# A change to a kernel

A Trainium2 kernel in Tile for eight cores. Each change is traced through the code before it is run; then its result is given, and at the end why.

## The inputs

From the reference program:

~~~python
kernel_name = 'mk_seq_postln_d1_jaxref_r8_8682ca'
_drawn_inputs = setup_float32
def setup_float32(seed: int=0):
    np.random.seed(seed)
    _w = jnp.asarray
    def _L0_attn_setup():
        import jax, jax.numpy as jnp
        import numpy as np
        import math
        B, T, E = (1, 256, 128)
        H = 16
        D = E // H
        L = 64
        key = jax.random.key(0)
        ks = jax.random.split(key, 7)
        s = lambda fan: 1.0 / math.sqrt(fan)
        return {'hidden_states': jax.random.normal(ks[0], (B, T, E), dtype=jnp.float32), 'Wq': jax.random.normal(ks[1], (E, E), dtype=jnp.float32) * s(E), 'Wk_down': jax.random.normal(ks[2], (L, E), dtype=jnp.float32) * s(E), 'Wv_down': jax.random.normal(ks[3], (L, E), dtype=jnp.float32) * s(E), 'q_to_latent': jax.random.normal(ks[4], (H, D, L), dtype=jnp.float32) * s(D), 'v_up': jax.random.normal(ks[5], (H, L, D), dtype=jnp.float32) * s(L), 'Wout': jax.random.normal(ks[6], (E, E), dtype=jnp.float32) * s(E)}
    _L0_attn_in = _L0_attn_setup()
    def _L0_ffn_setup():
        import jax, jax.numpy as jnp
        import numpy as np
        B, S, D = (4, 256, 128)
        E, H, TOP_K = (8, 256, 2)
        key = jax.random.key(0)
        k_x, k_g, k_w1, k_w2, k_w3 = jax.random.split(key, 5)
        s_d = 1.0 / np.sqrt(D)
        s_h = 1.0 / np.sqrt(H)
        return {'x': jax.random.normal(k_x, (B, S, D), dtype=jnp.float32), 'w_gate': jax.random.normal(k_g, (D, E), dtype=jnp.float32) * s_d, 'w1': jax.random.normal(k_w1, (E, D, H), dtype=jnp.float32) * s_d, 'w3': jax.random.normal(k_w3, (E, D, H), dtype=jnp.float32) * s_d, 'w2': jax.random.normal(k_w2, (E, H, D), dtype=jnp.float32) * s_h}
    _L0_ffn_in = _L0_ffn_setup()
    _d = {'L0_attn_hidden_states': _L0_attn_in['hidden_states'], 'L0_attn_Wq': _L0_attn_in['Wq'], 'L0_attn_Wk_down': _L0_attn_in['Wk_down'], 'L0_attn_Wv_down': _L0_attn_in['Wv_down'], 'L0_attn_q_to_latent': _L0_attn_in['q_to_latent'], 'L0_attn_v_up': _L0_attn_in['v_up'], 'L0_attn_Wout': _L0_attn_in['Wout'], 'L0_ffn_w_gate': _L0_ffn_in['w_gate'], 'L0_ffn_w1': _L0_ffn_in['w1'], 'L0_ffn_w3': _L0_ffn_in['w3'], 'L0_ffn_w2': _L0_ffn_in['w2']}
    _x0 = _d['L0_attn_hidden_states']
    _d['L0_attn_hidden_states'] = jax.random.normal(jax.random.fold_in(jax.random.key(0), 1), (16, 512, 128), dtype=_x0.dtype)
    del _x0
    return _d
def setup_float32(seed=0):
    import zlib
    import numpy as np
    out = dict(_drawn_inputs(seed))
    spreads = {}
    factors = {}
    for name, (base, spread) in spreads.items():
        noise = np.random.default_rng([zlib.crc32(name.encode()), seed]).standard_normal(out[name].shape)
        drawn = base * np.exp(spread * noise) if base else spread * noise
        out[name] = jnp.asarray(drawn.astype(out[name].dtype))
    for name, factor in factors.items():
        out[name] = (out[name] * factor).astype(out[name].dtype)
    return out
def setup_inputs():
    return {k: jnp.asarray(v).astype(jnp.bfloat16) for k, v in setup_float32(0).items()}
~~~

## The kernel

This version passes the check below.

~~~python
import concourse.bass as bass
import concourse.tile as tile
from concourse import mybir
BF = mybir.dt.bfloat16
F32 = mybir.dt.float32
ACT = mybir.ActivationFunctionType
ALU = mybir.AluOpType
GROUPS = [list(range(8))]
NB = 2
T = 512
H = 16
NE = 8
def input_shard_spec():
    return {"L0_attn_hidden_states": (("core_a", "core_b", "hbm"), None, None)}
def kernel(tc, ins, outs):
    nc = tc.nc
    hs = ins["L0_attn_hidden_states"]
    out = outs[0]
    with (
        tc.sbuf_pool(name="const", bufs=1) as cp,
        tc.sbuf_pool(name="work", bufs=3) as wp,
        tc.psum_pool(name="big", bufs=3) as bp,
        tc.psum_pool(name="acc", bufs=1) as ap,
        tc.manual_schedule(engines={mybir.EngineType.PE, mybir.EngineType.DVE, mybir.EngineType.Activation}),
    ):
        warm = cp.tile([128, 512], BF, name="warm")
        nc.vector.memset(warm[:], 0.0)
        wact = cp.tile([128, 1], F32, name="wact")
        nc.scalar.activation(wact[:], warm[:, 0:1], ACT.Exp)
        identb = cp.tile([128, 128], BF, name="identb")
        nc.gpsimd.memset(identb[:], 1.0)
        nc.gpsimd.affine_select(identb[:], identb[:], pattern=[[-1, 128]], compare_op=ALU.is_equal, fill=0.0, base=0, channel_multiplier=1)
        q2l = cp.tile([128, 64], BF, name="q2l")
        nc.sync.dma_start(out=q2l[:], in_=ins["L0_attn_q_to_latent"].rearrange("h d l -> (h d) l"))
        x = [cp.tile([128, 4, 128], BF, name=f"x{b}") for b in range(NB)]
        nc.sync.dma_start(out=x[0][:], in_=hs[0].rearrange("(p j) e -> p j e", j=4))
        wkd = cp.tile([64, 128], BF, name="wkd")
        nc.sync.dma_start(out=wkd[:], in_=ins["L0_attn_Wk_down"][:, :])
        wq = cp.tile([128, 128], BF, name="wq")
        nc.sync.dma_start(out=wq[:], in_=ins["L0_attn_Wq"][:, :])
        wvd = cp.tile([64, 128], BF, name="wvd")
        nc.sync.dma_start(out=wvd[:], in_=ins["L0_attn_Wv_down"][:, :])
        vup = cp.tile([64, 16, 8], BF, name="vup")
        nc.sync.dma_start(out=vup[:], in_=ins["L0_attn_v_up"].rearrange("h l d -> l h d"))
        nc.sync.dma_start(out=x[1][:], in_=hs[1].rearrange("(p j) e -> p j e", j=4))
        wout = cp.tile([128, 128], BF, name="wout")
        nc.sync.dma_start(out=wout[:], in_=ins["L0_attn_Wout"][:, :])
        wgb = cp.tile([128, 8], BF, name="wgb")
        nc.sync.dma_start(out=wgb[:], in_=ins["L0_ffn_w_gate"][:, :])
        w1 = cp.tile([128, NE, 256], BF, name="w1")
        nc.sync.dma_start(out=w1[:], in_=ins["L0_ffn_w1"].rearrange("e d h -> d e h"))
        w3 = cp.tile([128, NE, 256], BF, name="w3")
        nc.sync.dma_start(out=w3[:], in_=ins["L0_ffn_w3"].rearrange("e d h -> d e h"))
        w2 = cp.tile([128, NE, 2, 128], BF, name="w2")
        nc.sync.dma_start(out=w2[:], in_=ins["L0_ffn_w2"].rearrange("e (c p) d -> p e c d", p=128))
        hm = cp.tile([128, 16], F32, name="hm")
        nc.gpsimd.memset(hm[:], 1.0)
        nc.gpsimd.affine_select(hm[:], hm[:], pattern=[[-8, 16]], compare_op=ALU.is_ge, fill=0.0, base=0, channel_multiplier=1)
        nc.gpsimd.affine_select(hm[:], hm[:], pattern=[[8, 16]], compare_op=ALU.is_ge, fill=0.0, base=7, channel_multiplier=-1)
        tri = cp.tile([128, 64], BF, name="tri")
        nc.gpsimd.memset(tri[:], 1.0)
        for o in (0, 64):
            nc.gpsimd.affine_select(tri[o : o + 64, :], tri[o : o + 64, :], pattern=[[1, 64]], compare_op=ALU.is_ge, fill=0.0, base=0, channel_multiplier=-1)
        vd = [cp.tile([128, 8, 8, 18], BF, name=f"vd{b}") for b in range(NB)]
        pz = [cp.tile([128, 2, 4, 2, 64], BF, name=f"pz{i}") for i in range(3)]
        xd = [cp.tile([128, 8, 2, 64], BF, name=f"xd{b}") for b in range(NB)]
        def fill_v(b):
            nc.gpsimd.memset(vd[b][:], 0.0)
            nc.gpsimd.memset(vd[b][0:64, :, :, 8:9], 1.0)
            nc.gpsimd.memset(vd[b][64:128, :, :, 17:18], 1.0)
        nc.gpsimd.memset(pz[0][:, :, :, 0, :], 0.0)
        fill_v(0)
        km = [cp.tile([128, 8, 8, 2, 64], BF, name=f"km{b}") for b in range(NB)]
        wvT = cp.tile([128, 128], BF, name="wvT")
        wkT = cp.tile([128, 128], BF, name="wkT")
        wqT = cp.tile([128, 128], BF, name="wqT")
        woutT = cp.tile([128, 128], BF, name="woutT")
        wg = cp.tile([128, 8], F32, name="wg")
        q2lT = cp.tile([64, 128], BF, name="q2lT")
        xT = [cp.tile([128, T], BF, name=f"xT{b}") for b in range(NB)]
        qT = [cp.tile([128, T], BF, name=f"qT{b}") for b in range(NB)]
        kT = [cp.tile([128, T], BF, name=f"kT{b}") for b in range(NB)]
        pvt = [cp.tile([128, 4, 128], BF, name=f"pvt{b}") for b in range(NB)]
        x1 = [cp.tile([128, 4, 128], F32, name=f"x1{b}") for b in range(NB)]
        x1T = [cp.tile([128, T], BF, name=f"x1T{b}") for b in range(NB)]
        xg = [cp.tile([128, NE, T], BF, name=f"xg{b}") for b in range(NB)]
        neghalf = cp.tile([128, 4], F32, name="neghalf")
        identf = cp.tile([128, 128], F32, name="identf")
        iota8 = cp.tile([128, 8], F32, name="iota8")
        def bank(tag="misc"):
            return ap.tile([128, 512], F32, name=tag)
        def big():
            return bp.tile([128, 1024], F32, name="big")
        def tpose(dst, src, copy, ps):
            r, c = src.shape[0], src.shape[1]
            psb = ps[:].bitcast(BF)
            nc.tensor.transpose(psb[0:c, 0:r], src, identb[0:r, 0:r])
            copy(dst, psb[0:c, 0:r])
        def transpose_x(b, ps):
            psb = ps[:].bitcast(BF)
            for n in range(4):
                nc.tensor.transpose(psb[:, n * 128 : (n + 1) * 128], x[b][:, n, :], identb[:])
            return xT[b][:].rearrange("c (p j) -> c p j", j=4), psb[:, 0:512].rearrange("c (j p) -> c p j", j=4)
        def dup_x(b):
            nc.gpsimd.tensor_copy(xd[b][:], xT[b][:].rearrange("p (m s) -> p m s", m=8).unsqueeze(2).to_broadcast([128, 8, 2, 64]))
        def v_mm(b, half, tag):
            ps = bank(tag)
            for m in range(4):
                nc.tensor.matmul(ps[:, m * 128 : (m + 1) * 128], lhsT=xd[b][:, half * 4 + m, :, :].rearrange("p a s -> p (a s)"), rhs=wvT[:], start=True, stop=True)
            return ps[:].rearrange("p (m q a d) -> p m q a d", m=4, q=8, a=2)
        def v_evac(b, half, src):
            m = slice(half * 4, half * 4 + 4)
            nc.vector.tensor_copy(vd[b][0:64, m, :, 0:8], src[0:64, :, :, 0, :])
            nc.vector.tensor_copy(vd[b][64:128, m, :, 9:17], src[64:128, :, :, 1, :])
        def mask_k(b, q):
            for k in range(2):
                nc.vector.tensor_scalar(km[b][:, q, :, k, :], kT[b][:].rearrange("p (m s) -> p m s", m=8), hm[:, 2 * q + k : 2 * q + k + 1], None, op0=ALU.mult)
        def score(dst, b, q, m):
            nc.tensor.matmul(dst, lhsT=km[b][:, q, m, :, :].rearrange("p k s -> p (k s)"), rhs=qT[b][:, m * 64 : 512], start=True, stop=True)
        def expo(dst, src):
            nc.scalar.activation(dst, src, ACT.Exp, scale=0.125)
        def mask(dst, src, n):
            nc.vector.tensor_tensor(dst, src, tri[:].unsqueeze(1).to_broadcast([128, n, 64]), op=ALU.mult)
        def normalise(b, hh, acc):
            rs = wp.tile([128, 4, 8], F32, name="rs")
            a4 = acc[:, 0:288].rearrange("p (n h d) -> p n h d", n=4, h=8)
            nc.vector.reciprocal(rs[:], a4[:, :, :, 8])
            for n in range(4):
                nc.vector.tensor_tensor(
                    pvt[b][:, n, hh * 64 : hh * 64 + 64].rearrange("p (h d) -> p h d", h=8),
                    a4[:, n, :, 0:8],
                    rs[:, n, :].unsqueeze(2).to_broadcast([128, 8, 8]),
                    op=ALU.mult,
                )
        pvq = []
        late = []
        def run_pv(k):
            n = 0
            while pvq and n < k:
                kind, f = pvq[0]
                if kind == "mm":
                    pvq.pop(0)
                    f()
                    n += 1
                else:
                    if n:
                        return
                    pvq.pop(0)
                    f()
                    return
        def run_late():
            while late:
                late.pop(0)()
        def queue_pv(b, w, parts, a3, zz, accs):
            for i in range(2):
                q, a1, a2 = parts[i]
                c0 = (q % 4) * 18
                at = {0: (a1, 0), 1: (a1, 512), 2: (a2, 0), 3: (a2, 512), 4: (a3, i * 256), 5: (a2, 832), 6: (a2, 384), 7: (a1, 960)}
                for n in range(4):
                    for m in range(2 * n + 2):
                        if m == 2 * n + 1:
                            l = zz[:, i, n, :, :].rearrange("p a s -> p (a s)")
                        else:
                            t, o = at[m]
                            o += n * 128 - m * 64
                            l = t[:, o : o + 128]
                        first = w % 2 == 0 and i == 0 and n == 0 and m == 0
                        def mm(l=l, n=n, m=m, q=q, c0=c0, first=first):
                            if first:
                                accs.append(bank("pv"))
                            o = accs[0][:, n * 72 + c0 : n * 72 + c0 + 18]
                            nc.tensor.matmul(o, lhsT=l, rhs=vd[b][:, m, q, :], start=first, stop=m == 2 * n + 1, skip_group_check=True)
                        pvq.append(("mm", mm))
            if w % 2 == 1:
                pvq.append(("norm", lambda: normalise(b, w // 2, accs[0])))
                pvq.append(("gap", lambda: None))
        count = [0]
        def attention(b, side):
            accs = None
            for w in range(4):
                if w % 2 == 0:
                    accs = []
                parts = []
                zz = pz[count[0] % 3]
                count[0] += 1
                for i in range(2):
                    q = 2 * w + i
                    t1 = big()
                    score(t1[:, 0:512], b, q, 0)
                    score(t1[:, 512:960], b, q, 1)
                    score(t1[:, 960:1024], b, q, 7)
                    a1 = wp.tile([128, 1024], BF, name="a1", bufs=6)
                    expo(a1[:], t1[:])
                    run_late()
                    def m1(a1=a1, i=i):
                        mask(a1[:, 0:64].unsqueeze(1), a1[:, 0:64].unsqueeze(1), 1)
                        mask(zz[:, i, 0:4:3, 1, :], a1[:, 512:1024].rearrange("p (c s) -> p c s", s=64)[:, 0:8:7, :], 2)
                    late.append(m1)
                    run_pv(9)
                    next(side, None)
                    t2 = big()
                    score(t2[:, 0:384], b, q, 2)
                    score(t2[:, 384:512], b, q, 6)
                    score(t2[:, 512:832], b, q, 3)
                    score(t2[:, 832:1024], b, q, 5)
                    a2 = wp.tile([128, 1024], BF, name="a2", bufs=6)
                    expo(a2[:], t2[:])
                    run_late()
                    def m2(a2=a2, i=i):
                        e2 = a2[:, 0:512].rearrange("p (c s) -> p c s", s=64)[:, 0:7:6, :]
                        mask(e2, e2, 2)
                        mask(zz[:, i, 1:3, 1, :], a2[:, 512:1024].rearrange("p (c s) -> p c s", s=64)[:, 0:6:5, :], 2)
                    late.append(m2)
                    if b == 0 and q + 1 < 8:
                        mask_k(0, q + 1)
                    run_pv(9)
                    next(side, None)
                    parts.append((q, a1, a2))
                t3 = big()
                for i in range(2):
                    score(t3[:, i * 256 : i * 256 + 256], b, 2 * w + i, 4)
                a3 = wp.tile([128, 512], BF, name="a3", bufs=3)
                expo(a3[:], t3[:, 0:512])
                run_late()
                def m3(a3=a3):
                    e3 = a3[:].rearrange("p (i c s) -> p i c s", i=2, s=64)[:, :, 0, :]
                    mask(e3, e3, 2)
                late.append(m3)
                run_pv(6)
                next(side, None)
                queue_pv(b, w, parts, a3, zz, accs)
        def layernorm(src, n):
            st = wp.tile([128, 4, 6], F32, name="st")
            mv = wp.tile([128, 4, 2], F32, name="mv")
            rstd = wp.tile([128, 4], F32, name="rstd")
            for i in range(n):
                nc.vector.bn_stats(st[:, i, :], src[:, i, :])
            for i in range(n):
                nc.vector.bn_aggr(mv[:, i, :], st[:, i, :])
            nc.vector.tensor_scalar(rstd[:, 0:n], mv[:, 0:n, 1], 1e-5, None, op0=ALU.add)
            nc.gpsimd.tensor_tensor(rstd[:, 0:n], rstd[:, 0:n], neghalf[:, 0:n], op=ALU.pow)
            def scale(dst, eng):
                for i in range(n):
                    eng.tensor_scalar(dst[:, i, :], src[:, i, :], mv[:, i, 0:1], rstd[:, i : i + 1], op0=ALU.subtract, op1=ALU.mult)
            return scale
        def post(b, copy):
            psb = bank()[:].bitcast(BF)
            hT = wp.tile([128, 512], BF, name="hT")
            for n in range(4):
                nc.tensor.transpose(psb[:, n * 128 : (n + 1) * 128], pvt[b][:, n, :], identb[:])
            yield
            copy(hT[:], psb[:, 0:512])
            ps = bank()
            hTj = hT[:].rearrange("c (p j) -> c j p", j=4)
            for j in range(4):
                nc.tensor.matmul(ps[:, j * 128 : (j + 1) * 128], lhsT=hTj[:, j, :], rhs=woutT[:], start=True, stop=True)
            yield
            r = wp.tile([128, 4, 128], F32, name="r")
            nc.vector.tensor_tensor(r[:].rearrange("p n d -> p (n d)"), x[b][:].rearrange("p n d -> p (n d)"), ps[:], op=ALU.add)
            scale = layernorm(r, 4)
            yield
            scale(x1[b], nc.vector)
            ps = bank()
            for n in range(4):
                nc.tensor.transpose(ps[:, n * 128 : (n + 1) * 128], x1[b][:, n, :], identf[:])
            yield
            x1Tf = wp.tile([128, 512], F32, name="x1Tf")
            nc.vector.tensor_copy(x1Tf[:], ps[:])
            copy(x1T[b][:], ps[:])
            ps = bank()
            for n in range(4):
                nc.tensor.matmul(ps[:, n * 8 : (n + 1) * 8], lhsT=x1Tf[:, n * 128 : (n + 1) * 128], rhs=wg[:], start=True, stop=True)
            yield
            lg = wp.tile([128, 4, 8], F32, name="lg")
            nc.vector.tensor_copy(lg[:].rearrange("p n e -> p (n e)"), ps[:, 0:32])
            top = wp.tile([128, 4, 8], F32, name="top")
            ix = wp.tile([128, 4, 8], mybir.dt.uint16, name="ix")
            th = wp.tile([128, 4, 2], F32, name="th2")
            m1 = wp.tile([128, 4, 8], F32, name="m1")
            m2 = wp.tile([128, 4, 8], F32, name="m2")
            g = wp.tile([128, 4, 8], BF, name="g")
            ixf = wp.tile([128, 4, 2], F32, name="ixf")
            for n in range(4):
                nc.vector.max(top[:, n, :], lg[:, n, :])
            nc.vector.tensor_tensor(th[:, :, 0:1], top[:, :, 0:1], top[:, :, 1:2], op=ALU.subtract)
            nc.scalar.activation(th[:, :, 0:1], th[:, :, 0:1], ACT.Tanh, scale=0.5)
            for n in range(4):
                nc.vector.max_index(ix[:, n, :], top[:, n, :], lg[:, n, :])
            nc.vector.tensor_copy(ixf[:], ix[:, :, 0:2])
            nc.vector.tensor_tensor(m1[:], iota8[:].unsqueeze(1).to_broadcast([128, 4, 8]), ixf[:, :, 0:1].to_broadcast([128, 4, 8]), op=ALU.is_equal)
            nc.vector.tensor_tensor(m2[:], iota8[:].unsqueeze(1).to_broadcast([128, 4, 8]), ixf[:, :, 1:2].to_broadcast([128, 4, 8]), op=ALU.is_equal)
            nc.vector.tensor_scalar(th[:, :, 1:2], th[:, :, 0:1], -0.5, 0.5, op0=ALU.mult, op1=ALU.add)
            nc.vector.tensor_scalar(th[:, :, 0:1], th[:, :, 0:1], 0.5, 0.5, op0=ALU.mult, op1=ALU.add)
            nc.vector.tensor_tensor(m2[:], m2[:], th[:, :, 1:2].to_broadcast([128, 4, 8]), op=ALU.mult)
            nc.vector.tensor_tensor(m1[:], m1[:], th[:, :, 0:1].to_broadcast([128, 4, 8]), op=ALU.mult)
            nc.vector.tensor_tensor(g[:], m1[:], m2[:], op=ALU.add)
            psb = bank()[:].bitcast(BF)
            for n in range(4):
                nc.tensor.transpose(psb[0:8, n * 128 : (n + 1) * 128], g[:, n, :], identb[:])
            yield
            gT = wp.tile([8, 512], BF, name="gT")
            nc.vector.tensor_copy(gT[:], psb[0:8, 0:512])
            gd = tc.dram_tile([8, 512], BF, name=f"gd{b}")
            nc.sync.dma_start(out=gd[:], in_=gT[:])
            gb = cp.tile([128, NE, 512], BF, name=f"gb{b}")
            for e in range(0, NE, 4):
                nc.sync.dma_start(out=gb[:, e : e + 4, :], in_=gd[e : e + 4, :].partition_broadcast(128))
            def apply(e):
                nc.vector.tensor_tensor(xg[b][:, e : e + 2, :], gb[:, e : e + 2, :], x1T[b][:].unsqueeze(1).to_broadcast([128, 2, 512]), op=ALU.mult)
            applies[b] = apply
        applies = {}
        def silu(t1):
            u = wp.tile([128, 1024], BF, name="u", bufs=4)
            nc.scalar.activation(u[:], t1[:], ACT.Silu)
            return u
        def times(u, t3):
            hx = wp.tile([128, 1024], BF, name="hx", bufs=4)
            nc.vector.tensor_tensor(hx[:], u[:], t3[:], op=ALU.mult)
            return hx
        def up(dst, w, e, c, rhs):
            nc.tensor.matmul(dst, lhsT=w[:, e, c * 128 : (c + 1) * 128], rhs=rhs, start=True, stop=True)
        class Experts:
            def __init__(self, b, half=None):
                self.b, self.half = b, half
                self.n = NE if half is None else NE // 2
                self.y = None
                self.hx = {}
                self.done = 0
            def h(self, w, rhs, k):
                t = big()
                if self.half is None:
                    for c in range(2):
                        up(t[:, c * 512 : (c + 1) * 512], w, k, c, rhs(k))
                else:
                    for i in range(4):
                        up(t[:, i * 256 : (i + 1) * 256], w, 2 * k + i // 2, i % 2, rhs(2 * k + i // 2))
                return t
            def tok(self):
                return slice(0, 512) if self.half is None else slice(self.half * 256, self.half * 256 + 256)
            def h1(self, k):
                return self.h(w1, lambda e: x1T[self.b][:, self.tok()], k)
            def h3(self, k):
                return self.h(w3, lambda e: xg[self.b][:, e, self.tok()], k)
            def down(self, upto):
                while self.done <= upto:
                    k = self.done
                    self.done += 1
                    if self.y is None:
                        self.y = bank("pv" if self.half in (None, 1) else "misc")
                    hx = self.hx[k]
                    nj, ne, wd = (4, 1, 512) if self.half is None else (2, 2, 256)
                    for j in range(nj):
                        for i in range(2 * ne):
                            nc.tensor.matmul(self.y[:, j * 128 : (j + 1) * 128], lhsT=hx[:, i * wd + j * 128 : i * wd + j * 128 + 128], rhs=w2[:, k * ne + i // 2, i % 2, :], start=(k == 0 and i == 0 and j == 0), stop=(k == self.n - 1 and i == 2 * ne - 1), skip_group_check=True)
        def finish(b, j0, n, y, eng):
            mine = cp.tile([128, n, 128], BF, name=f"mine{b}{j0}")
            every = cp.tile([128, 8, n * 128], BF, name=f"every{b}{j0}")
            r = wp.tile([128, n, 128], F32, name="r")
            nc.vector.tensor_tensor(r[:].rearrange("p n d -> p (n d)"), x1[b][:, j0 : j0 + n, :].rearrange("p n d -> p (n d)"), y[:, 0 : n * 128], op=ALU.add)
            scale = layernorm(r, n)
            yield
            scale(mine, eng)
            with tc.collective(replica_groups=GROUPS, shared_outs=[every[:]], sems=1) as cc:
                (recv,) = cc.sems
                cc.remote_dma_broadcast_einops(every[:], mine[:].rearrange("p n d -> p (n d)"), remote_sem=recv, repeat="R p f -> S p R f")
                cc.wait_inc(recv, 16, acquire=[every[:]])
            nc.sync.dma_start(
                out=out.rearrange("(r b) (p j) d -> b p r j d", b=2, j=4)[b][:, :, j0 : j0 + n, :].rearrange("p r j d -> p r (j d)"),
                in_=every[:],
            )
        fill = bank("pv")
        def keep_warm(n):
            for _ in range(n):
                nc.tensor.matmul(fill[:, 0:256], lhsT=warm[:, 0:128], rhs=warm[:, 0:256], start=True, stop=True)
        keep_warm(7)
        tpose(q2lT[:], q2l[:], nc.vector.tensor_copy, big())
        keep_warm(2)
        ps = big()
        nc.tensor.matmul(ps[:, 0:128], lhsT=wkd[:], rhs=q2lT[:], start=True, stop=True)
        nc.vector.tensor_copy(wkT[:], ps[:, 0:128])
        dst, src = transpose_x(0, big())
        nc.vector.tensor_copy(dst[:, 0:64, :], src[:, 0:64, :])
        nc.scalar.copy(dst[:, 64:128, :], src[:, 64:128, :])
        dup_x(0)
        tpose(wqT[:], wq[:], nc.scalar.copy, big())
        keep_warm(2)
        ps = big()
        nc.tensor.matmul(ps[:, 0:512], lhsT=wkT[:], rhs=xT[0][:], start=True, stop=True)
        nc.scalar.copy(kT[0][:], ps[:, 0:512])
        ps = big()
        nc.tensor.matmul(ps[:, 0:512], lhsT=wqT[:], rhs=xT[0][:], start=True, stop=True)
        nc.vector.tensor_copy(qT[0][:], ps[:, 0:512])
        mask_k(0, 0)
        keep_warm(3)
        for q in range(8):
            nc.gpsimd.memset(km[1][:, q, :, :, :], 0.0)
        def side0():
            ps = bank()
            nc.tensor.matmul(ps[:, 0:128], lhsT=wvd[:], rhs=vup[:].rearrange("l h d -> l (h d)"), start=True, stop=True)
            yield
            nc.vector.tensor_copy(wvT[:], ps[:, 0:128])
            yield
            va, vb = v_mm(0, 0, "misc"), v_mm(0, 1, "pv")
            yield
            v_evac(0, 0, va)
            yield
            v_evac(0, 1, vb)
            fill_v(1)
            for t in pz[1:]:
                nc.gpsimd.memset(t[:, :, :, 0, :], 0.0)
            dst, src = transpose_x(1, bank())
            yield
            nc.vector.tensor_copy(dst, src)
            dup_x(1)
            yield
            ps = bank()
            nc.tensor.matmul(ps[:], lhsT=wkT[:], rhs=xT[1][:], start=True, stop=True)
            yield
            nc.vector.tensor_copy(kT[1][:], ps[:])
            for h in range(H):
                s8 = slice(8 * h, 8 * h + 8)
                nc.sync.dma_start(out=km[1][s8, h // 2, :, h % 2, :], in_=kT[1][s8, :].rearrange("p (m s) -> p m s", m=8))
            yield
            ps = bank()
            nc.tensor.matmul(ps[:], lhsT=wqT[:], rhs=xT[1][:], start=True, stop=True)
            yield
            nc.vector.tensor_copy(qT[1][:], ps[:])
            yield
            va = v_mm(1, 0, "misc")
            yield
            v_evac(1, 0, va)
            yield
            va = v_mm(1, 1, "misc")
            yield
            v_evac(1, 1, va)
            yield
            tpose(woutT[:], wout[:], nc.vector.tensor_copy, bank())
            nc.vector.tensor_copy(wg[:], wgb[:])
            nc.gpsimd.memset(neghalf[:], -0.5)
            nc.gpsimd.tensor_copy(identf[:], identb[:])
            nc.gpsimd.iota(iota8[:], pattern=[[1, 8]], base=0, channel_multiplier=0, allow_small_or_imprecise_dtypes=True)
        def side1():
            for _ in range(8):
                yield
            yield from post(0, nc.vector.tensor_copy)
            for _ in range(5):
                yield
            for e in range(0, NE, 2):
                applies[0](e)
                yield
        sd = side0()
        attention(0, sd)
        for _ in sd:
            pass
        sd = side1()
        attention(1, sd)
        m0 = Experts(0)
        t1 = m0.h1(0)
        u = silu(t1)
        run_late()
        while pvq:
            run_pv(100)
        for _ in sd:
            pass
        t3 = m0.h3(0)
        m0.hx[0] = times(u, t3)
        sd = post(1, nc.scalar.copy)
        next(sd)
        for e in range(1, NE):
            t1 = m0.h1(e)
            t3 = m0.h3(e)
            next(sd, None)
            u = silu(t1)
            m0.hx[e] = times(u, t3)
            m0.down(e - 2)
        for _ in sd:
            pass
        m0.down(NE - 1)
        fin = finish(0, 0, 4, m0.y, nc.gpsimd)
        next(fin)
        for e in range(0, NE, 2):
            applies[1](e)
        for _ in fin:
            pass
        prev = None
        for half in range(2):
            m = Experts(1, half)
            for k in range(m.n):
                t1 = m.h1(k)
                t3 = m.h3(k)
                u = silu(t1)
                m.hx[k] = times(u, t3)
                if k == 0 and prev is not None:
                    prev.down(prev.n - 1)
                    fin = finish(1, 0, 2, prev.y, nc.gpsimd)
                    next(fin)
                elif k == 1 and prev is not None:
                    for _ in fin:
                        pass
                m.down(k - 2)
            prev = m
        prev.down(prev.n - 1)
        for _ in finish(1, 2, 2, prev.y, nc.vector):
            pass
~~~

## The check

Each version is built for the chip and then run in the instruction-level simulator with its race detector on. The run must end, and the outputs must be finite and agree with the reference within bounds. A version can fail by a data race, a semaphore race, a deadlock, NaN or inf, wrong values, a read of memory that it has not written, or a refusal by the build. The simulator fills memory that was never written with NaN and refuses most reads of bytes that still belong to an earlier tile. Tile gives a tile its slot at its first write; tiles of one tag take their slots in the order in which the code first writes them, while other ready work may be reordered; a deadlock over slots is found when the kernel is built.

## Change 1, to the kernel above

~~~diff
--- before.py
+++ after.py
@@ -132,26 +132,25 @@
                     rs[:, n, :].unsqueeze(2).to_broadcast([128, 8, 8]),
                     op=ALU.mult,
                 )
+        slot = [0]
         pvq = []
         late = []
         def run_pv(k):
             n = 0
-            while pvq and n < k:
-                kind, f = pvq[0]
-                if kind == "mm":
-                    pvq.pop(0)
-                    f()
-                    n += 1
-                else:
-                    if n:
-                        return
-                    pvq.pop(0)
-                    f()
+            while pvq and n < k and pvq[0][0] <= slot[0]:
+                _, kind, f = pvq[0]
+                if kind != "mm" and n:
                     return
-        def run_late():
-            while late:
+                pvq.pop(0)
+                f()
+                n = n + 1 if kind == "mm" else k
+        def run_late(keep=2):
+            while len(late) > keep:
                 late.pop(0)()
         def queue_pv(b, w, parts, a3, zz, accs):
+            last = b == NB - 1 and w == 3
+            ready = slot[0] + 3
+            mine = []
             for i in range(2):
                 q, a1, a2 = parts[i]
                 c0 = (q % 4) * 18
@@ -170,10 +169,12 @@
                                 accs.append(bank("pv"))
                             o = accs[0][:, n * 72 + c0 : n * 72 + c0 + 18]
                             nc.tensor.matmul(o, lhsT=l, rhs=vd[b][:, m, q, :], start=first, stop=m == 2 * n + 1, skip_group_check=True)
-                        pvq.append(("mm", mm))
+                        mine.append((ready, "mm", mm, last and m == 4))
+            mine.sort(key=lambda t: t[3])
+            pvq.extend(t[:3] for t in mine)
             if w % 2 == 1:
-                pvq.append(("norm", lambda: normalise(b, w // 2, accs[0])))
-                pvq.append(("gap", lambda: None))
+                pvq.append((ready, "norm", lambda: normalise(b, w // 2, accs[0])))
+                pvq.append((ready, "gap", lambda: None))
         count = [0]
         def attention(b, side):
             accs = None
@@ -198,6 +199,7 @@
                     late.append(m1)
                     run_pv(9)
                     next(side, None)
+                    slot[0] += 1
                     t2 = big()
                     score(t2[:, 0:384], b, q, 2)
                     score(t2[:, 384:512], b, q, 6)
@@ -211,10 +213,11 @@
                         mask(e2, e2, 2)
                         mask(zz[:, i, 1:3, 1, :], a2[:, 512:1024].rearrange("p (c s) -> p c s", s=64)[:, 0:6:5, :], 2)
                     late.append(m2)
-                    if b == 0 and q + 1 < 8:
-                        mask_k(0, q + 1)
+                    if b == 0 and q + 3 < 8:
+                        mask_k(0, q + 3)
                     run_pv(9)
                     next(side, None)
+                    slot[0] += 1
                     parts.append((q, a1, a2))
                 t3 = big()
                 for i in range(2):
@@ -226,8 +229,9 @@
                     e3 = a3[:].rearrange("p (i c s) -> p i c s", i=2, s=64)[:, :, 0, :]
                     mask(e3, e3, 2)
                 late.append(m3)
-                run_pv(6)
+                run_pv(7)
                 next(side, None)
+                slot[0] += 1
                 queue_pv(b, w, parts, a3, zz, accs)
         def layernorm(src, n):
             st = wp.tile([128, 4, 6], F32, name="st")
@@ -372,9 +376,9 @@
         def keep_warm(n):
             for _ in range(n):
                 nc.tensor.matmul(fill[:, 0:256], lhsT=warm[:, 0:128], rhs=warm[:, 0:256], start=True, stop=True)
-        keep_warm(7)
+        keep_warm(8)
         tpose(q2lT[:], q2l[:], nc.vector.tensor_copy, big())
-        keep_warm(2)
+        keep_warm(3)
         ps = big()
         nc.tensor.matmul(ps[:, 0:128], lhsT=wkd[:], rhs=q2lT[:], start=True, stop=True)
         nc.vector.tensor_copy(wkT[:], ps[:, 0:128])
@@ -383,15 +387,16 @@
         nc.scalar.copy(dst[:, 64:128, :], src[:, 64:128, :])
         dup_x(0)
         tpose(wqT[:], wq[:], nc.scalar.copy, big())
-        keep_warm(2)
+        keep_warm(4)
         ps = big()
         nc.tensor.matmul(ps[:, 0:512], lhsT=wkT[:], rhs=xT[0][:], start=True, stop=True)
         nc.scalar.copy(kT[0][:], ps[:, 0:512])
         ps = big()
         nc.tensor.matmul(ps[:, 0:512], lhsT=wqT[:], rhs=xT[0][:], start=True, stop=True)
         nc.vector.tensor_copy(qT[0][:], ps[:, 0:512])
-        mask_k(0, 0)
-        keep_warm(3)
+        for q in range(3):
+            mask_k(0, q)
+        keep_warm(9)
         for q in range(8):
             nc.gpsimd.memset(km[1][:, q, :, :, :], 0.0)
         def side0():
@@ -457,7 +462,8 @@
         m0 = Experts(0)
         t1 = m0.h1(0)
         u = silu(t1)
-        run_late()
+        run_late(0)
+        slot[0] += 10
         while pvq:
             run_pv(100)
         for _ in sd:
~~~

### Trace

1. The diff, hunk by hunk.
 - `slot = [0]` is a counter. `run_pv` gates each queue entry on `pvq[0][0] <= slot[0]`.
 - `run_late(keep=2)` leaves two deferred masks queued. These are closures that write `a1`, `a2`, `a3` and the `pz` tiles.
 - `queue_pv` stamps entries with `ready = slot[0] + 3`, and for the last group sorts the m == 4 products to the end. It touches tag "pv".
 - `attention` increments `slot` after each of its five steps per w. It masks `km[0]` three q ahead. The third `run_pv` takes 7 instead of 6.
 - The `keep_warm` counts rise (bank "pv", tile `fill`). Three `mask_k` calls stand at the start.
 - The tail uses `run_late(0)` and `slot[0] += 10`.

2. `run_pv` arithmetic. For "mm", n grows by one. For "norm" and "gap", n becomes k and the loop ends; with n nonzero they return first. This is the old behaviour plus the gate. All entries are 3-tuples after `t[:3] for t in mine`, so the unpacking holds.

3. The km masks. Before the loop, q = 0, 1, 2 are masked; step q then masks q+3, so 3 to 7 come at q = 0 to 4. Each precedes its first `score`, which closes the question of an unwritten `km[0]`.

4. Are masks emitted before the products that read them? Steps are numbered by `slot`. w=0 takes steps 0 to 4.
 - After step 2, late = [m1(i0), m2(i0), m1(i1)].
 - Step 3 runs m1(i0) and appends m2(i1).
 - Step 4 runs m2(i0) and appends m3. Late is now [m1(i1), m2(i1), m3].
 - `queue_pv` sees slot 5, so ready = 8.
 - Steps 5, 6 and 7 run m1(i1), m2(i1) and m3, and step 8 starts the products.
 In time, every mask is emitted before its products. Whether each one writes the right tile is a separate question.

5. Which tile do the delayed masks write? The printed definitions are `def m1(a1=a1, i=i):` and `def m2(a2=a2, i=i):`, with bodies naming `zz[:, i, 0:4:3, 1, :]` and `zz[:, i, 1:3, 1, :]`. `a1`, `a2` and `i` are bound at definition. `zz` is not: it is a local of `attention`, looked up when the closure runs, and `zz = pz[count[0] % 3]` rebinds it at the top of every w.
 - Formerly `run_late` drained everything, so m2(i1) ran at the t3 step of the same w. Only m3, which does not name `zz`, crossed into the next w.
 - Now m1(i1) and m2(i1) of w=0 run at steps 5 and 6, after `zz` has become `pz[1]`. They write `pz[1][:, 1, :, 1, :]`.

6. Does anything else write `pz[0][:, 1, :, 1, :]` first? The fill is `nc.gpsimd.memset(pz[0][:, :, :, 0, :], 0.0)`, which covers only index 0 of the fourth axis. The next `zz = pz[0]` is w=3, at step 15. Until then these bytes have no writer.

7. When are they read? `queue_pv` received `zz` as an argument, so its operand is the true `pz[0]`: `l = zz[:, i, n, :, :]` for m == 2n+1. Each q has 2+4+6+8 = 20 products.
 - Step 8 emits 9 and step 9 emits 7, 16 in all. Step 10 emits 9, reaching product 25.
 - Products 21 and 22 are i=1, n=0, m=0 and m=1. Product 22 therefore loads `pz[0][:, 1, 0, :, :]` as its stationary operand at step 10.
 - Half of its 128 columns were never written, five steps before any possible writer. This does not depend on the schedule: no program-order writer precedes the read. It is a finding.

8. The middle trips repeat it. w=1's i=1 masks go to `pz[2]` at steps 10 and 11, while its products read `pz[1]`, holding w=0's values. Those alone would be wrong values, after the NaN.

9. Is `normalise` still ahead of `post(0)`?
 - w0 ends at step 12. w1 fills 13 to 17, with norm at 18 and gap at 19.
 - w2 starts at step 20 (four steps of 9) and ends at step 24 with 4, leaving 3 for w3, whose ready is 23.
 - w3 counts 12, 21, 30, 39 at steps 25 to 28 and ends at step 29. Its norm is step 30.
 - `side1` uses eight yields at steps 20 to 27, then enters `post` at step 28. The transposes there read `pvt[0][:, n, :]`, all 128 columns, while columns 64 to 127 are written by that norm at step 30.
 By the same count the old schedule put the norm at step 27. The added gate of three steps overturns the order, giving a second unwritten read.

10. Slots of `a1` (6 buffers, two per w): w's pair is reused from step 5(w+3). The ends 12, 17, 24 and 29 stand before 15, 20, 25 and 30. For w4, products run at steps 32 to 36: i0 is finished by step 34, before reuse at 35, and i1 at 36, before reuse at 37. No slot cycle appears.

11. The sort in the last group keeps m == 0 first, so `first` and its `start` stay ahead for a bank opened there. Its group's bank is in fact opened by w=2. `stop` arriving before m == 4 is harmless on the chip: by the Trainium skill's PSUM page, setting last_mm has no observable effect.

12. The extra `keep_warm` matmuls write `fill` from the initialised `warm`, with no new operand. The tail `slot[0] += 10` lifts the gate past the last ready value, so `while pvq` ends.

13. Weighing. Two certain unwritten reads exist. The first met is the matmul on `pz[0]` with i=1, caused by late binding of `zz`; the transpose of `pvt[0]` comes later. NaN and wrong values would only follow from these. The forecast is a stop on a read of memory that was never written.

Verdict before the run: it reads memory that it has not written, or goes out of bounds (chance of passing: 3 in 100).

### Result

The version read memory that it had not written, or went out of bounds.

~~~text
concourse.bass_interp.WorkerFailure: Worker process crashed during simulation: 1 (exit code 1), 2 (exit code 1), 3 (exit code 1), 4 (exit code 1), 5 (exit code 1), 6 (exit code 1), 7 (exit code 1), 8 (exit code 1)
Worker 1 raised RuntimeError: Attempt to read data for sbuf tensor pz0_149 (id: 25) accessed memory that's partially uninitialized
(The other workers' errors are in this exception's `raised`, and on stderr.)
~~~

## Why change 1 failed

Another version passed the same check. Against the failing version:

~~~diff
--- before.py
+++ after.py
@@ -121,7 +121,9 @@
             nc.scalar.activation(dst, src, ACT.Exp, scale=0.125)
         def mask(dst, src, n):
             nc.vector.tensor_tensor(dst, src, tri[:].unsqueeze(1).to_broadcast([128, n, 64]), op=ALU.mult)
+        normed = set()
         def normalise(b, hh, acc):
+            normed.add((b, hh))
             rs = wp.tile([128, 4, 8], F32, name="rs")
             a4 = acc[:, 0:288].rearrange("p (n h d) -> p n h d", n=4, h=8)
             nc.vector.reciprocal(rs[:], a4[:, :, :, 8])
@@ -193,7 +195,7 @@
                     a1 = wp.tile([128, 1024], BF, name="a1", bufs=6)
                     expo(a1[:], t1[:])
                     run_late()
-                    def m1(a1=a1, i=i):
+                    def m1(a1=a1, i=i, zz=zz):
                         mask(a1[:, 0:64].unsqueeze(1), a1[:, 0:64].unsqueeze(1), 1)
                         mask(zz[:, i, 0:4:3, 1, :], a1[:, 512:1024].rearrange("p (c s) -> p c s", s=64)[:, 0:8:7, :], 2)
                     late.append(m1)
@@ -208,7 +210,7 @@
                     a2 = wp.tile([128, 1024], BF, name="a2", bufs=6)
                     expo(a2[:], t2[:])
                     run_late()
-                    def m2(a2=a2, i=i):
+                    def m2(a2=a2, i=i, zz=zz):
                         e2 = a2[:, 0:512].rearrange("p (c s) -> p c s", s=64)[:, 0:7:6, :]
                         mask(e2, e2, 2)
                         mask(zz[:, i, 1:3, 1, :], a2[:, 512:1024].rearrange("p (c s) -> p c s", s=64)[:, 0:6:5, :], 2)
@@ -445,8 +447,9 @@
             nc.gpsimd.tensor_copy(identf[:], identb[:])
             nc.gpsimd.iota(iota8[:], pattern=[[1, 8]], base=0, channel_multiplier=0, allow_small_or_imprecise_dtypes=True)
         def side1():
-            for _ in range(8):
+            while (0, 1) not in normed:
                 yield
+            yield
             yield from post(0, nc.vector.tensor_copy)
             for _ in range(5):
                 yield
~~~

`def m1(a1=a1, i=i):` and `def m2(a2=a2, i=i):` freeze their tile and index, but look up `zz` only when called. `zz = pz[count[0] % 3]` rebinds it for each `w`. With `run_late(keep=2)`, the `i=1` masks of the first group run at slots 5 and 6, when `zz` is already `pz[1]`, so nothing writes `pz[0][:, 1, :, 1, :]` before slot 15. The start-up memset covers only index 0 of the fourth axis.

`queue_pv` received `pz[0]` as an argument. Its products start at slot 8: 9, then 7, then 9. Product 22 (`i=1`, `n=0`, `m=1`) therefore loads that unwritten half at slot 10. The message names `pz0_149` as partially uninitialized; it does not name the instruction, so product 22 is the likely one. The rule is in the code: Python closures bind late.

The passing kernel has the same two `def` lines. Its `run_late` emptied the list, so `i=1` masks ran before `zz` moved.

`zz=zz` in both definitions cures this rather than silencing the check. A chip would be harmed (not run): the masked blocks go to the wrong tile, and products use stale bytes or an earlier group's values.

The trace in hindsight. The forecast was right, and by the real cause. Step 5 decided it, with steps 6 and 7 placing the missing writer and the read. Recounted: late masks at slots 5, 6, 7; products 16 by slot 9 and 25 by slot 10; next possible writer at slot 15. 

The result settles the doubt over `pz0`. It does not show step 9's second fault, since the run stopped first (not run): `post(0)` is entered at slot 28 while the norm writing columns 64 to 127 comes at slot 30, against slot 27 formerly. The passing version does not have it: `while (0, 1) not in normed:` makes `side1` wait. No step leaned on left-out lines.

To carry over. When a change defers closures past the loop trip that made them, check each free name they use against every later rebinding, and find who writes the bytes the consumer reads. Recount, too, any fixed number of yields that placed a reader after the delayed work.
